# A change to a kernel

A Trainium2 kernel in raw Bass. Each change is traced through the code before it is run; then its result is given, and at the end why.

## The inputs

From the reference program:

~~~python
kernel_name = 'mk_conv_attn_hybrid_d2_conv_nhwc1024_r4_ac42e3'
~~~

The reference program's inputs, by name, type and shape:

~~~text
x: float32 [16, 16, 16, 256]
L0_conv_t: float32 [16]
L0_conv_weights1: float32 [16, 16, 16, 2]
L0_conv_ke_weights: float32 [4, 8, 32]
L0_conv_ke_bias: float32 [1, 1, 32]
L1_attn_W_q: float32 [256, 256]
L1_attn_W_k: float32 [256, 256]
L1_attn_W_v: float32 [256, 256]
L1_attn_W_o: float32 [256, 256]
L1_ffn_router_w: float32 [256, 8]
L1_ffn_w_fc: float32 [8, 256, 1024]
L1_ffn_w_proj: float32 [8, 1024, 256]
~~~

## The kernel

This version passes the check below. Parts that the changes do not touch are left out, as marked.

~~~python
from contextlib import ExitStack
import numpy as np
import concourse.bass as bass
from concourse import mybir
F32 = mybir.dt.float32
BF16 = mybir.dt.bfloat16
F32R = mybir.dt.float32r
I32 = mybir.dt.int32
ALU = mybir.AluOpType
ACT = mybir.ActivationFunctionType
AX_X = mybir.AxisListType.X
P = 128
B, HT, WI, D = 16, 16, 16, 256
TOK = B * HT * WI
SEQ = HT * WI
NT = TOK // P
DH = D // P
MODES = 16
MC = 2 * MODES
NG = WI * MC // P
HEADS, MIDCH = 4, 32
# ... lines 22 to 25 left out
E, DFF = 8, 1024
FC = DFF // P
PICKS = 2
PAIRS = B // 2
EARLY_PAIRS = PAIRS - 2
PT = NT // PAIRS
# ... lines 32 to 35 left out
ROW = D + E + 1
REGION = TOK + GS
LATE = 3
# ... lines 39 to 43 left out
TWO_PI = 2.0 * np.pi
PI_LOW = 3.1415925
def two_pi_parts():
    parts, rest = [], TWO_PI
# ... lines 48 to 53 left out
CONV_PARTS = (NG * WI * 2, NG * WI * 2, 3 * MC, DH * MC, P, 2)
# ... lines 55 to 58 left out
def constants():
# ... lines 60 to 73 left out
    half = MIDCH // 2
# ... lines 75 to 89 left out
def hybrid_block(nc, x_tok_d, x_ch_d, time_in_d, conv_in_d, w_in_d, attn_in_d, w_ffn_d, c_ident_d, c_idft_d, c_fill_d,
                 c_ids_d, c_numbers_d, out_d, slots_d):
    with ExitStack() as ctx:
# ... lines 93 to 113 left out
        def at(name, shape, dt=F32):
            return place("attention", name, shape, dt)
# ... lines 116 to 121 left out
        def sem(name):
            return ctx.enter_context(nc.semaphore(name))
# ... lines 124 to 134 left out
        mixr_w, mixi_w, masks, dft, group, bias = split(conv_in[:, :], CONV_PARTS)
# ... lines 136 to 138 left out
        idft = cv("idft", [MC, D])
        w_in = cv("w_in", [P, 4, DH, D])
# ... lines 141 to 165 left out
        x = at("x", [P, NT, D])
# ... lines 167 to 170 left out
        experts = experts.rearrange("p (n t e) -> p n t e", n=2, t=PT)
# ... lines 172 to 175 left out
        idft_parts = at("idft_parts", [3 * MC, D], F32R)
        ids = at("ids", [P, NT], I32)
        fill = place("sent", "fill", [P, 2, ROW])
        rows = place("sent", "rows", [P, NT, ROW])
        spec = at("spec", [MC, TOK])
        qk_w = at("qk_w", [P, DH, D])
        vo_w = at("vo_w", [P, DH, D])
# ... lines 183 to 188 stand in the diff
        g_t = at("g_t", [P, DH, SEQ])
        v_b = at("v_b", [P, 2, D])
        p_b = at("p_b", [P, 3 * P])
        p_t = at("p_t", [P, 3 * P])
        nmax = at("nmax", [P, 2])
        rsum = at("rsum", [P, 2])
        rinv = at("rinv", [P, 2])
        logits = at("logits", [P, PT, E])
        hot = at("hot", [P, PICKS, PT, E])
        cand = at("cand", [P, PT, E])
        rest = at("rest", [P, PT, E])
        best = at("best", [P, PICKS, PT])
        key = at("key", [P, PT])
        gap = at("gap", [P, PT])
        ratio = at("ratio", [P, PT])
        pick_w = at("pick_w", [P, PICKS, PT])
        part = at("part", [P, PICKS, PT, E])
        picked = at("picked", [P, PT, E])
        before = at("before", [P, PT, E])
        where = at("where", [P, PT, E])
        slot_f = at("slot_f", [P, PICKS, PT])
        slot = place("always", "slot", [P, PAIRS, PICKS, PT], I32)
# ... lines 211 to 219 left out
        w_ffn = place("weights", "w_ffn", [P, E, DH * DFF + FC * D])
# ... lines 221 to 223 left out
        pj_hi, pj_lo = (ff(n, [P, FC, D], F32R) for n in ("pj_hi", "pj_lo"))
        h_hi, h_lo = (ff(n, [P, FC, GS], F32R) for n in ("h_hi", "h_lo"))
        x_hi, x_lo = (ff(n, [P, DH, GS], F32R) for n in ("x_hi", "x_lo"))
        y = ff("y", [P, 2, D])
        psT1, psT2, psG, psV, psS, psP, psO, psI = banks = [ps(n) for n in (
            "psT1", "psT2", "psG", "psV", "psS", "psP", "psO", "psI")]
        ld_emb, ld_qkvo, ld_conv, ld_attn, ld_ident, ld_idft = (
            sem(n) for n in ("ld_emb", "ld_qkvo", "ld_conv", "ld_attn", "ld_ident", "ld_idft"))
        ld_x = [sem("ld_x_first"), sem("ld_x_rest")]
        ld_xc = [sem(f"ld_xc{c}") for c in range(CHUNKS)]
        emb_step, emb_ready, sin_ready, temb_mm, temb_step, temb_ready = (
            sem(n) for n in ("emb_step", "emb_ready", "sin_ready", "temb_mm", "temb_step", "temb_ready"))
        mix_built, wabs_step, wabs_ready, norm_mm, inv_step, inv_ready = (
            sem(n) for n in ("mix_built", "wabs_step", "wabs_ready", "norm_mm", "inv_step", "inv_ready"))
        qkvo_mm, qkvo_ready = sem("qkvo_mm"), sem("qkvo_ready")
        gn_step, gn_stats, gn_mm, gn_var, gn_sd, gn_rs, gn_done, gn_done_dve = (
            sem(n) for n in ("gn_step", "gn_stats", "gn_mm", "gn_var", "gn_sd", "gn_rs", "gn_done", "gn_done_dve"))
        dft_mm, z_ready, mix_mm, spec_ready = (sem(n) for n in ("dft_mm", "z_ready", "mix_mm", "spec_ready"))
# ... lines 242 to 249 stand in the diff
            sem(n) for n in ("mask_ready", "nmax_ready", "probs_ready", "pt_mm", "pt_ready", "pv_mm", "rinv_ready"))
        x2_ready, xn2_ready, t2_mm, xn2t_ready, r_mm, logits_ready = (
            sem(n) for n in ("x2_ready", "xn2_ready", "t2_mm", "xn2t_ready", "r_mm", "logits_ready"))
        power_ready = sem("power_ready")
        ld_route, ld_numbers, ids_ready, pick_step, ones_ready = (
            sem(n) for n in ("ld_route", "ld_numbers", "ids_ready", "pick_step", "ones_ready"))
        pool_passed, dve_passed, sp_passed, act_passed = (
            sem(n) for n in ("pool_passed", "dve_passed", "sp_passed", "act_passed"))
        top_step, gap_ready, ratio_ready, weights_ready, before_ready = (
            sem(n) for n in ("top_step", "gap_ready", "ratio_ready", "weights_ready", "before_ready"))
        where_mm, where_read, slot_step, slot_ready, x2_stored = (
            sem(n) for n in ("where_mm", "where_read", "slot_step", "slot_ready", "x2_stored"))
        scattered_early, scattered_ending = sem("scattered_early"), sem("scattered_ending")
        spec_lower = sem("spec_lower")
        wabs_summed, exp_loaded = sem("wabs_summed"), sem("exp_loaded")
        need_step, slots_complete, late_ready = sem("need_step"), sem("slots_complete"), sem("late_ready")
        rows_ready = sem("rows_ready")
        counts_mm, plan_step, plan_ready, filled_up, idle_stored = (
            sem(n) for n in ("counts_mm", "plan_step", "plan_ready", "filled_up", "idle_stored"))
        ld_w = sem("ld_w")
        xg_loaded, xg_t_mm, x_hi_ready, x_lo_ready, meta_read, up_mm, gelu_done, h_hi_ready, h_ready = (
            sem(n) for n in ("xg_loaded", "xg_t_mm", "x_hi_ready", "x_lo_ready", "meta_read", "up_mm", "gelu_done", "h_hi_ready", "h_ready"))
        fc_hi_ready, fc_lo_ready, pj_hi_ready, pj_lo_ready, down_mm, y_ready, id_ready, y_added = (
            sem(n) for n in ("fc_hi_ready", "fc_lo_ready", "pj_hi_ready", "pj_lo_ready", "down_mm", "y_ready", "id_ready", "y_added"))
# ... lines 274 to 276 left out
        def on(b):
            return not isinstance(b, int) or 0 <= b < B
        def later(b):
            return not isinstance(b, int) or b > 0
# ... lines 281 to 284 left out
        def slots_there(eng):
            eng.wait_ge(scattered_early, SENT * EARLY_PAIRS)
            eng.wait_ge(scattered_ending, SENT * (PAIRS - EARLY_PAIRS))
            eng.wait_ge(filled_up, 16 * E)
        def load_group(eng, g):
            at_row = eng.value_load(table[0:1, 1, bass.ds(g, 1)], min_val=0, max_val=IDLE_ROW)
            eng.dma_start(xg[:, :, :], slots_d[bass.ds(at_row, GS)].rearrange("(s p) r -> p s r", p=P)).then_inc(xg_loaded, 16)
# ... lines 292 to 296 left out
        SENT = 16 * PT * PICKS
        NORM_TILES = slice(0, 2), slice(2, 4)
        def ending(j):
            return j >= EARLY_PAIRS
        def counts_bank(j):
            return psG if ending(j) else psT2
        def g_on(g):
            return not isinstance(g, int) or 0 <= g < GROUPS
        def run_groups(eng, body):
            body(0, 0)
            pairs = (GROUPS - 2) // 2
            with eng.Fori(0, pairs) as i:
                body(i * 2 + 1, 1)
                body(i * 2 + 2, 0)
            for g in range(1 + 2 * pairs, GROUPS):
                body(g, g % 2)
        def on_pair(j):
# ... lines 314 to 320 stand in the diff
            sp.dma_start(time_in[:, :], time_in_d).then_inc(ld_emb, 16)
            sp.dma_start(conv_in[:, :], conv_in_d).then_inc(ld_conv, 16)
            for c in range(CHUNKS):
                n = TOK // CHUNKS
                sp.dma_start(xc[:, :, c * n:(c + 1) * n],
                             x_ch_d.rearrange("(h p) n -> p h n", p=P)[:, :, c * n:(c + 1) * n]).then_inc(ld_xc[c], 16)
# ... lines 327 to 330 left out
            for n, at in enumerate((slice(0, NT // 4), slice(NT // 4, NT))):
# ... lines 332 to 336 left out
            sp.dma_start(slots_d[IDLE_ROW:IDLE_ROW + GS].rearrange("(s p) r -> p s r", p=P), fill[:, :, :]).then_inc(idle_stored, 16)
            sp.dma_start(out_d[TOK:TOK + GS].rearrange("(s p) d -> p s d", p=P), fill[:, :, 0:D]).then_inc(x2_stored, 16)
# ... lines 339 to 344 left out
            with sp.Fori(0, B) as b:
                sp.wait_ge(x2_ready, b * 2 + 2)
                sp.dma_start(out_d[bass.ds(b * SEQ, SEQ)].rearrange("(s p) d -> p s d", p=P),
                             x[:, bass.ds(b * 2, 2), :]).then_inc(x2_stored, 16)
            sp.wait_ge(plan_ready, 2)
            for e in range(E):
                at_row = sp.value_load(tail[0:1, e:e + 1], min_val=e * REGION, max_val=e * REGION + TOK)
                sp.dma_start(slots_d[bass.ds(at_row, GS)].rearrange("(s p) r -> p s r", p=P),
# ... lines 353 to 370 left out
        def _(pool):
# ... lines 372 to 375 left out
            for src, dst, m in ((mixr_w, mix_r, 0), (mixi_w, mix_i, 1)):
                for g in range(NG):
                    nc.gpsimd.tensor_tensor(
                        dst[:, g], src[:, g].unsqueeze(2).broadcast_to([P, WI, MODES, 2]),
                        masks[:, m].rearrange("p (a x c) -> p a x c", a=1, c=2).broadcast_to([P, WI, MODES, 2]),
                        ALU.mult).then_inc(mix_built, 1)
            pool.wait_ge(wabs_summed, 1)
            nc.gpsimd.tensor_tensor(
                mix_abs[:, :], wabs_sum[:, :].rearrange("p (o x c) -> p o x c", x=1, c=1).broadcast_to([P, WI, MODES, 2]),
                masks[:, 2].rearrange("p (a x c) -> p a x c", a=1, c=2).broadcast_to([P, WI, MODES, 2]),
                ALU.mult).then_inc(mix_built, 1)
# ... lines 387 to 392 left out
            nc.gpsimd.tensor_tensor(idft_parts[MC:2 * MC, :], idft[:, :], idft_parts[0:MC, :].bitcast(F32),
                                    ALU.subtract).then_inc(idft_ready, 1)
# ... lines 395 to 397 left out
            def rsqrt(b, norm):
                t = NORM_TILES[norm]
                pool.wait_ge(var_ready[norm], b + 1)
                nc.gpsimd.tensor_tensor(rs[:, t], rs[:, t], power[:, t], ALU.pow).then_inc(rs_ready[norm], 1)
            def split_spec(b):
                this = spec[:, bass.ds(b * SEQ, SEQ)]
                pool.wait_ge(idft_mm, b)
                gate()
                nc.gpsimd.tensor_copy(spec_parts[0:MC, :], this).then_inc(spec_upper, 1)
                pool.wait_ge(spec_upper, b + 1)
                gate()
                nc.gpsimd.tensor_tensor(spec_parts[2 * MC:, :], this, spec_parts[0:MC, :].bitcast(F32),
# ... lines 410 to 440 stand in the diff
            run_attention(pool, pool_slot)
            def add(g):
                if later(g):
                    pool.wait_ge(y_added, g * 32)
                pool.wait_ge(meta_read, g * 2 + 2)
                gate()
                nc.gpsimd.tensor_copy(add_id[:, :], slot_id[:, bass.ds(g, 1), :]).then_inc(id_ready, 1)
# ... lines 448 to 450 left out
                for s in range(2):
                    nc.gpsimd.indirect_dma_start(
                        out_d, bass.IndirectOffsetOnAxis(ap=add_id[:, s:s + 1], axis=0), y[:, s, :], None,
                        compute_op=ALU.add).then_inc(y_added, 16)
            def proj_lower(g):
                e = pool.value_load(table[0:1, 0, bass.ds(g, 1)], min_val=0, max_val=E - 1)
                for a in range(2):
                    pool.wait_ge(pj_hi_ready, g * 2 + a + 1)
                    nc.gpsimd.tensor_tensor(
                        pj_lo[:, 4 * a:4 * a + 4, :],
                        w_ffn[:, bass.ds(e, 1), (2 + a) * DFF:(3 + a) * DFF].rearrange("p a (c d) -> p (a c) d", d=D),
                        pj_hi[:, 4 * a:4 * a + 4, :].bitcast(F32), ALU.subtract).then_inc(pj_lo_ready, 1)
# ... lines 463 to 473 left out
        def _(act):
# ... lines 475 to 480 left out
            for c in range(CHUNKS):
# ... lines 482 to 484 left out
                for n in range(CT if c < CHUNKS - 1 else CT // 2):
                    tile = gn_tile(c, n)
                    nc.scalar.activation(tile, tile, ACT.Identity, scale=grs[:, c, n:n + 1],
                                         bias=gnb[:, c, n:n + 1]).then_inc(gn_done, 1)
            act.wait_ge(temb_ready, 1)
            nc.scalar.activation(tpow[:, :], tabs[:, :], ACT.Exp, scale=-1.0).then_inc(exp_loaded, 1)
# ... lines 491 to 493 left out
            def copy(out, src, done, **kw):
                nc.scalar.activation(out, src, ACT.Copy, **kw).then_inc(done, 1)
            def normed_in(b):
                act.wait_ge(t1_mm, b + 1)
                if later(b):
                    act.wait_ge(s_mm, b)
                copy(xn_t[:, :, :], psT1[:, :], xnt_ready)
            def keys_in(b):
                act.wait_ge(g_mm, b + 1)
                copy(g_t[:, :, :], psG[:, :], gt_ready, scale=float(D) ** -0.5)
            def router_in(b):
                act.wait_ge(t2_mm, b + 1)
                if later(b):
                    act.wait_ge(r_mm, b)
                copy(xn2_t[:, :, :], psT2[:, :], xn2t_ready)
            def probs_out(b):
                act.wait_ge(pt_mm, b + 1)
                if later(b):
                    act.wait_ge(pv_mm, b)
                copy(p_t[:, :], psP[:, 0:3 * P], pt_ready)
            def values(b):
                act.wait_ge(v_mm, b + 1)
                if later(b):
                    act.wait_ge(pv_mm, b)
                copy(v_b[:, :, :], psV[:, :], v_ready)
            def pick_ratio(j):
                act.wait_ge(gap_ready, j + 1)
                if later(j):
                    act.wait_ge(weights_ready, j)
                nc.scalar.activation(ratio[:, :], gap[:, :], ACT.Exp).then_inc(ratio_ready, 1)
            def softmax(b):
                act.wait_ge(nmax_ready, b + 1)
                if later(b):
                    act.wait_ge(pt_mm, b)
                    act.wait_ge(rinv_ready, b)
                nc.scalar.activation(p_b[:, 0:P], psS[:, 0:P], ACT.Exp, bias=nmax[:, 0:1],
                                     accum_out=rsum[:, 0:1]).then_inc(probs_ready, 1)
                nc.scalar.activation(p_b[:, P:3 * P], psS[:, P:3 * P], ACT.Exp, bias=nmax[:, 1:2],
                                     accum_out=rsum[:, 1:2]).then_inc(probs_ready, 1)
# ... lines 533 to 555 stand in the diff
            def fc_upper(g, par):
                e = expert_of(g)
                landed = act.value_load(table[0:1, 2, bass.ds(g, 1)], min_val=16, max_val=16 * E)
                if not isinstance(g, int) or g > 1:
                    act.wait_ge(up_mm, g * 4 - 4)
                act.wait_ge(ld_w, landed)
                for a in range(DH):
                    copy(fc_hi[par][:, a, :], w_ffn[:, bass.ds(e, 1), a * DFF:(a + 1) * DFF].rearrange("p a f -> p (a f)"),
                         fc_hi_ready)
            def proj_upper(g, a):
                e = expert_of(g)
                if later(g):
                    act.wait_ge(down_mm, g * 2 + a - 1)
                copy(pj_hi[:, 4 * a:4 * a + 4, :],
                     w_ffn[:, bass.ds(e, 1), (2 + a) * DFF:(3 + a) * DFF].rearrange("p a (c d) -> p (a c) d", d=D),
                     pj_hi_ready)
            def x_upper(g):
                act.wait_ge(xg_t_mm, g + 1)
                if later(g):
# ... lines 575 to 579 left out
            def outputs(g):
                act.wait_ge(down_mm, g * 2 + 2)
                if later(g):
                    act.wait_ge(y_added, g * 32)
                for s, bank in enumerate((psP, psO)):
                    nc.scalar.activation(y[:, s, :], bank[:, 0:D], ACT.Copy,
                                         scale=slot_w[:, bass.ds(g, 1), s]).then_inc(y_ready, 1)
# ... lines 587 to 606 left out
            act.wait_ge(scattered_early, SENT * EARLY_PAIRS)
# ... lines 608 to 619 left out
        def _(dve):
# ... lines 621 to 639 left out
            v.scalar_tensor_tensor(a, a, angles[:, 1:2], near, ALU.mult, ALU.add).then_inc(emb_ready, 1)
            dve.wait_ge(ld_conv, 16)
            flat = mixr_w[:, :, :, :].rearrange("p g o c -> p (g o) c")
            v.tensor_tensor(sq[:, :, :], flat, flat, ALU.mult).then_inc(wabs_step, 1)
            dve.wait_ge(wabs_step, 1)
            v.tensor_tensor(wsq[:, :], sq[:, :, 0], sq[:, :, 1], ALU.add).then_inc(wabs_step, 1)
            def time_weights():
# ... lines 647 to 651 left out
                v.tensor_tensor(tsq[:, :, :], temb[:, :, :], temb[:, :, :], ALU.mult).then_inc(temb_step, 1)
# ... lines 653 to 664 left out
            def gn_moments(c):
# ... lines 666 to 669 left out
                gn_link(v.tensor_tensor(gsq[:, c, :], mean, mean, ALU.mult))
                v.tensor_tensor(var, var, gsq[:, c, :], ALU.add).then_inc(gn_stats, 1)
            def gn_variance(c):
                dve.wait_ge(gn_mm, c + 1)
                gn_link(v.tensor_copy(ggm[:, c, :, :], psO[:, 0:2 * CT]))
                gn_link(v.tensor_tensor(gsq[:, c, :], ggm[:, c, :, 0], ggm[:, c, :, 0], ALU.mult))
                gn_link(v.tensor_tensor(gvar[:, c, :], ggm[:, c, :, 1], gsq[:, c, :], ALU.subtract))
                v.tensor_scalar(gvar[:, c, :], gvar[:, c, :], GN_EPS, None, ALU.add).then_inc(gn_var, 1)
            def gn_scale(c):
                dve.wait_ge(gn_sd, c + 1)
                gn_link(v.reciprocal(grs[:, c, :], gsd[:, c, :]))
                v.scalar_tensor_tensor(gnb[:, c, :], ggm[:, c, :, 0], -1.0, grs[:, c, :], ALU.mult, ALU.mult).then_inc(gn_rs, 1)
# ... lines 682 to 698 left out
            for n in range(CT // 2, CT):
                tile = gn_tile(CHUNKS - 1, n)
                v.tensor_scalar(tile, tile, ggm[:, CHUNKS - 1, n, 0:1], grs[:, CHUNKS - 1, n:n + 1], ALU.subtract,
                                ALU.mult).then_inc(gn_done_dve, 1)
# ... lines 703 to 705 left out
            for g in range(NG):
                dve.wait_ge(dft_mm, g + 1)
                for z, c in ((zr, 0), (zi, 1)):
                    v.tensor_tensor(z[:, g, :, :], banks[g][:, 0:B * HT],
                                    temb[:, c:c + 1, :].broadcast_to([P, B, HT]), ALU.mult).then_inc(z_ready, 1)
            dve.wait_ge(inv_ready, 1)
            for o in range(WI):
# ... lines 713 to 716 left out
                v.tensor_tensor(spec[:, :].rearrange("p (b t o) -> p b t o", b=B, o=WI)[:, :, :, o],
                                banks[4 + og][quarter, 0:B * HT],
                                inv[quarter, og * HT:(og + 1) * HT].unsqueeze(1).broadcast_to([32, B, HT]),
                                ALU.mult).then_inc(spec_ready, 1)
            def tiles_of(b):
                return x[:, bass.ds(b * 2, 2), :]
            def conv_out(b):
                dve.wait_ge(idft_mm, b + 1)
                v.tensor_tensor(tiles_of(b), psI[:, :], tiles_of(b), ALU.add).then_inc(x1_ready, 1)
            def sums_inverse(b):
                dve.wait_ge(probs_ready, b * 2 + 2)
                v.reciprocal(rinv[:, :], rsum[:, :]).then_inc(rinv_ready, 1)
            def attn_out(b):
                dve.wait_ge(pv_mm, b + 1)
                dve.wait_ge(rinv_ready, b + 1)
                x_in = tiles_of(b)
                for s in range(2):
                    v.scalar_tensor_tensor(x_in[:, s, :], psO[:, s * D:(s + 1) * D], rinv[:, s:s + 1], x_in[:, s, :],
                                           ALU.mult, ALU.add).then_inc(x2_ready, 1)
# ... lines 736 to 752 stand in the diff
                    dve.wait_ge(probs_ready, b * 2)
                v.tensor_reduce(nmax[:, 0:1], psS[:, 0:P], AX_X, ALU.max, negate=True)
# ... lines 755 to 775 stand in the diff
                    then(v.tensor_reduce(key[:, :], cand[:, :, :], AX_X, ALU.max))
# ... lines 777 to 783 stand in the diff
                assert count[0] == STEPS
            def count_picks(j):
                if later(j):
                    dve.wait_ge(where_mm, j)
                    v.tensor_tensor(before[:, 0], before[:, PT - 1], picked[:, PT - 1], ALU.add).then_inc(before_ready, 1)
                else:
                    v.memset(before[:, 0], 0.0).then_inc(before_ready, 1)
                dve.wait_ge(before_ready, j * (PT + 1) + 1)
                v.tensor_tensor(picked[:, :, :], hot[:, 0], hot[:, 1], ALU.add).then_inc(before_ready, 1)
                for t in range(1, PT):
                    dve.wait_ge(before_ready, j * (PT + 1) + t + 1)
                    v.tensor_tensor(before[:, t], before[:, t - 1], picked[:, t - 1], ALU.add).then_inc(before_ready, 1)
            def weigh(j):
                STEPS = 5
                count = [0]
                def then(ins):
                    count[0] += 1
                    ins.then_inc(pick_step, 1)
                    dve.wait_ge(pick_step, j * STEPS + count[0])
# ... lines 803 to 805 left out
                then(v.tensor_tensor(pick_w[:, 1, :], ratio[:, :], pick_w[:, 0, :], ALU.mult))
                v.tensor_tensor(part[:, 0], hot[:, 0], wide(pick_w[:, 0, :]), ALU.mult).then_inc(pick_step, 1)
                count[0] += 1
                then(v.tensor_tensor(part[:, 1], hot[:, 1], wide(pick_w[:, 1, :]), ALU.mult))
                assert count[0] == STEPS
                v.tensor_tensor(rows[:, j * PT:(j + 1) * PT, ROW_W:ROW_W + E], part[:, 0], part[:, 1], ALU.add).then_inc(weights_ready, 1)
                dve.wait_ge(weights_ready, j + 1)
            def find_slots(j):
                dve.wait_ge(where_mm, j + 1)
                v.tensor_tensor(where[:, :, :], counts_bank(j)[:, WHERE:WHERE + PT * E], experts[:, 1], ALU.add).then_inc(where_read, 1)
                dve.wait_ge(where_read, j + 1)
                for n in range(PICKS):
                    v.tensor_tensor(part[:, n], hot[:, n], where[:, :, :], ALU.mult).then_inc(slot_step, 1)
                dve.wait_ge(slot_step, j * 3 + 2)
                v.tensor_reduce(slot_f[:, :, :], part[:, :, :, :], AX_X, ALU.add).then_inc(slot_step, 1)
                dve.wait_ge(slot_step, j * 3 + 3)
                v.tensor_copy(slot[:, j], slot_f[:, :, :]).then_inc(slot_ready, 1)
            def need_of_first():
                v.tensor_scalar(need[:, :], where[:, 0, 0:1], float(GS), -1.0,
                                ALU.is_ge, ALU.mult).then_inc(need_step, 1)
                dve.wait_ge(need_step, 1)
# ... lines 827 to 856 stand in the diff
                    for s in range(2):
                        alone(x2_ready, k * 2 + s - 1)
# ... lines 859 to 880 stand in the diff
            dve.wait_ge(spec_upper, 1)
            v.tensor_tensor(spec_parts[2 * MC:, :], spec[:, 0:SEQ], spec_parts[0:MC, :].bitcast(F32),
                            ALU.subtract).then_inc(spec_lower, 1)
            dve.wait_ge(ld_x[0], 16)
            run_attention(dve, dve_slot)
            plan_steps = [0]
# ... lines 887 to 891 left out
            step(v.tensor_tensor(before[:, 0], before[:, PT - 1], picked[:, PT - 1], ALU.add))
# ... lines 893 to 898 left out
            step(v.tensor_scalar(n_groups, n_slots, 1.0 / GS, 127.5 / GS, ALU.mult, ALU.add))
            step(v.tensor_scalar(n_groups, n_groups, MAGIC, None, ALU.add))
            step(v.tensor_scalar(n_groups, n_groups, MAGIC, None, ALU.subtract))
            step(v.tensor_tensor_scan(ends, ones, n_groups, 0.0, ALU.mult, ALU.add))
# ... lines 903 to 905 left out
            step(v.tensor_tensor(past_end[:, :, :], past[:, :, :], all_ends, ALU.mult))
            step(v.tensor_reduce(plan[:, 0, :], past[:, :, :], AX_X, ALU.add))
            step(v.tensor_reduce(plan[:, 1, :], past_end[:, :, :], AX_X, ALU.max))
            step(v.tensor_tensor(plan[:, 1, :], numbers[:, :, 0], plan[:, 1, :], ALU.subtract))
            step(v.tensor_scalar(plan[:, 2, :], plan[:, 0, :], float(E), float(GS), ALU.is_lt, ALU.mult))
            step(v.tensor_tensor(plan[:, 1, :], plan[:, 1, :], plan[:, 2, :], ALU.mult))
            step(v.scalar_tensor_tensor(plan[:, 1, :], plan[:, 0, :], float(REGION), plan[:, 1, :], ALU.mult, ALU.add))
# ... lines 913 to 915 left out
            step(v.tensor_scalar(plan[:, 2, :], plan[:, 3, :], float(E - LATE), float(-E), ALU.is_ge, ALU.mult))
            step(v.scalar_tensor_tensor(plan[:, 2, :], plan[:, 3, :], float(LATE), plan[:, 2, :], ALU.add, ALU.add))
            step(v.tensor_copy(table[:, 0, :], plan[:, 2, :]))
            step(v.tensor_scalar(plan[:, 3, :], plan[:, 3, :], 16.0, 16.0, ALU.mult, ALU.add))
            v.tensor_copy(table[:, 2, :], plan[:, 3, :]).then_inc(plan_ready, 1)
            for n in range(LATE - 1):
                first = ends[:, E - LATE + n - 1:E - LATE + n]
                step(v.tensor_scalar(behind_f[:, n:n + 1], first, 1.0, float(LATE_BEHIND[n]), ALU.max, ALU.min))
            step(v.tensor_scalar(behind_f[:, :], behind_f[:, :], 16.0, None, ALU.mult))
            v.tensor_copy(late_need[:, :], behind_f[:, :]).then_inc(late_ready, 1)
            def expert_of(g):
                return dve.value_load(table[0:1, 0, bass.ds(g, 1)], min_val=0, max_val=E - 1)
            def lower(out, whole, upper, done):
                v.tensor_tensor(out, whole, upper.bitcast(F32), ALU.subtract).then_inc(done, 1)
            def fc_lower(g, par, e):
                for a in range(DH):
                    dve.wait_ge(fc_hi_ready, g * 2 + a + 1)
                    lower(fc_lo[par][:, a, :], w_ffn[:, bass.ds(e, 1), a * DFF:(a + 1) * DFF].rearrange("p a f -> p (a f)"),
# ... lines 934 to 943 left out
            def slot_meta(g):
                at = dve.value_load(table[0:1, 3, bass.ds(g, 1)], min_val=0, max_val=E - 1) + ROW_W
                alone(xg_loaded, g * 16 + 16)
                v.tensor_copy(slot_w[:, bass.ds(g, 1), :].rearrange("p a s -> p s a"), xg[:, :, bass.ds(at, 1)]).then_inc(meta_read, 1)
                v.tensor_copy(slot_id[:, bass.ds(g, 1), :].rearrange("p a s -> p s a"),
# ... lines 949 to 968 left out
        def _(pe):
# ... lines 970 to 973 left out
            mm(psT1[:, HT:2 * HT], temb_iw[:, :], emb[:, :], start=True, stop=True).then_inc(temb_mm, 1)
# ... lines 975 to 1027 left out
            def idft_of(b):
                pe.wait_ge(spec_upper_act, b + 1)
                pe.wait_ge(spec_lower, b + 1)
                if later(b):
                    pe.wait_ge(x1_ready, b)
                for s in range(2):
                    ins = mm(psI[:, s * D:(s + 1) * D], spec_parts[:, s * P:(s + 1) * P], idft_parts[:, :], start=True, stop=True)
                ins.then_inc(idft_mm, 1)
            def transposes(b, rows_in, bank, ready, done, bank_read, pairs_read=None):
                pe.wait_ge(ready, b * 2 + 2)
                if later(b):
                    pe.wait_ge(bank_read, b)
                if pairs_read is not None:
                    pe.wait_ge(where_read, pairs_read)
                for hh in range(DH):
                    for s in range(2):
                        ins = nc.tensor.transpose(bank[:, hh * SEQ + s * P:hh * SEQ + (s + 1) * P],
                                                  rows_in[:, s, hh * P:(hh + 1) * P], ident[:, :])
                ins.then_inc(done, 1)
            def query_keys(b):
                pe.wait_ge(xnt_ready, b + 1)
                if later(b):
# ... lines 1050 to 1055 left out
            def values(b):
                pe.wait_ge(xnt_ready, b + 1)
                if later(b):
                    pe.wait_ge(v_ready, b)
                for s in range(2):
                    for hh in range(DH):
                        ins = mm(psV[:, s * D:(s + 1) * D], xn_t[:, hh, s * P:(s + 1) * P], vo_w[:, hh, :],
                                 start=(hh == 0), stop=(hh == DH - 1))
                ins.then_inc(v_mm, 1)
            def route(b):
                pe.wait_ge(xn2t_ready, b + 1)
                for s in range(2):
                    for hh in range(DH):
                        ins = mm(psT2[:, s * E:(s + 1) * E], xn2_t[:, hh, s * P:(s + 1) * P],
                                 router[:, hh, :], start=(hh == 0), stop=(hh == DH - 1))
                ins.then_inc(r_mm, 1)
            def count_before(j):
                pe.wait_ge(before_ready, (j + 1) * (PT + 1))
                if ending(j):
                    pe.wait_ge(gt_ready, B)
                    pe.wait_ge(where_read, j)
                bank = counts_bank(j)[:, WHERE:WHERE + PT * E]
                mm(bank, counting[:, 0, :], picked[:, :, :], start=True, stop=False)
                mm(bank, counting[:, 1, :], before[:, :, :], start=False, stop=True).then_inc(where_mm, 1)
            def scores(b):
                pe.wait_ge(gt_ready, b + 1)
                if later(b):
                    pe.wait_ge(probs_ready, b * 2)
                for s in range(2):
                    block = psS[:, s * P:(2 * s + 1) * P]
                    q = [g_t[:, hh, s * P:(s + 1) * P] for hh in range(DH)]
                    keys = [xn_t[:, hh, 0:(s + 1) * P] for hh in range(DH)]
                    mm(block, q[0], keys[0], start=True, stop=False)
                    mm(block[:, s * P:(s + 1) * P], ident_16[:, :], causal_16[:, :], start=False, stop=False)
                    ins = mm(block, q[1], keys[1], start=False, stop=True)
                ins.then_inc(s_mm, 1)
            def probs_t(b):
                pe.wait_ge(probs_ready, b * 2 + 2)
                if later(b):
                    pe.wait_ge(pt_ready, b)
                for n in range(3):
                    ins = nc.tensor.transpose(psP[:, n * P:(n + 1) * P], p_b[:, n * P:(n + 1) * P], ident[:, :])
                ins.then_inc(pt_mm, 1)
            def attend(b):
                pe.wait_ge(pt_ready, b + 1)
                pe.wait_ge(v_ready, b + 1)
                if later(b):
                    pe.wait_ge(x2_ready, b * 2)
# ... lines 1104 to 1134 stand in the diff
            pe.wait_ge(mask_ready, 2)
            run_attention(pe, pe_slot)
            pe.wait_ge(plan_step, 1)
            pe.wait_ge(where_read, PAIRS)
            mm(psS[:, 0:E], counting[:, 1, :], before[:, 0], start=True, stop=True).then_inc(counts_mm, 1)
            def three(w_hi, w_lo, m_hi, m_lo):
                return (w_hi, m_hi), (w_hi, m_lo), (w_lo, m_hi)
            def x_transposes(g):
                pe.wait_ge(xg_loaded, g * 16 + 16)
                if later(g):
# ... lines 1145 to 1150 left out
            def up(g, par):
                pe.wait_ge(x_lo_ready, g + 1)
                pe.wait_ge(fc_lo_ready, g * 2 + 2)
                for f in range(FC):
                    c = f // 2
                    if f % 2 == 0 and later(g):
# ... lines 1157 to 1165 left out
            def down(g):
                if later(g):
                    pe.wait_ge(y_ready, g * 2)
                for f in range(FC):
# ... lines 1170 to 1173 left out
                    for s, bank in enumerate((psP, psO)):
                        for n, (w, m) in enumerate(three(h_hi, h_lo, pj_hi, pj_lo)):
                            ins = mm(bank[:, 0:D], w[:, f, s * P:(s + 1) * P], m[:, f, :],
# ... lines 1177 to 1186 left out
def laid_out(i):
    f = {n: np.asarray(a) for n, a in i.items()}
    flat = f["x"].reshape(TOK, D)
    w = f["L0_conv_weights1"]
    swapped = w[..., ::-1]
    mixr = np.stack([w, swapped], axis=3)
    mixi = np.stack([swapped, w], axis=3)
    def rows(a):
# ... lines 1195 to 1203 left out
    bias = np.broadcast_to(kb[None, :, None, :], (4, MODES, 2, 2)).reshape(P, 2)
    w_fc = f["L1_ffn_w_fc"].reshape(E, DH, P, DFF).transpose(0, 2, 1, 3).reshape(E, P, DH * DFF)
    w_proj = f["L1_ffn_w_proj"].reshape(E, FC, P, D).transpose(0, 2, 1, 3).reshape(E, P, FC * D)
    w_ffn = np.concatenate([w_fc, w_proj], axis=2)
# ... lines 1208 to 1232 left out
~~~

## The check

Each version is built for the chip and then run in the instruction-level simulator with its race detector on. The run must end, and the outputs must be finite and agree with the reference within bounds. A version can fail by a data race, a semaphore race, a deadlock, NaN or inf, wrong values, a read of memory that it has not written, or a refusal by the build. The simulator fills memory that was never written with NaN and refuses most reads of bytes that still belong to an earlier tile. The race detector takes semaphore waits and drains, with what follows from them, as order. Queue order serves between TensorE's matmuls and transposes, except in the row-tile case below; on another engine it does not order a compute instruction's write after an earlier compute instruction's read, whatever the distance. It also counts as data races, when nothing orders them, two engines on one PSUM bank and 32-partition quadrant, reads included; two matmuls from different row tiles of one tiling mode into one bank and quadrant; and two Pool instructions in which different Q7 cores both read or both write the same 16 partitions, the cores being counted from each operand's start partition. A wait on an engine's compute instruction covers its earlier compute instructions. Most reads of SBUF or PSUM bytes last written under another tensor's name are refused, padding included.

## Change 1, to the kernel above

~~~diff
--- before.py
+++ after.py
@@ -183,6 +183,7 @@
         st = at("st", [P, 4, 6])
         mv = at("mv", [P, 4, 2])
         rs = at("rs", [P, 4])
+        shift = at("shift", [P, 4])
         xn = at("xn", [P, 2, D])
         xn_t = at("xn_t", [P, DH, SEQ])
         xn2_t = at("xn2_t", [P, DH, SEQ])
@@ -242,8 +243,8 @@
         idft_step, idft_ready = sem("idft_step"), sem("idft_ready")
         spec_upper, spec_upper_act, idft_mm, x1_ready, xn_ready = (
             sem(n) for n in ("spec_upper", "spec_upper_act", "idft_mm", "x1_ready", "xn_ready"))
-        stats_ready, mv_ready, var_ready, rs_ready = (
-            [sem(f"{n}{norm}") for norm in (1, 2)] for n in ("stats_ready", "mv_ready", "var_ready", "rs_ready"))
+        stats_ready, mv_ready, var_ready, rs_ready, shift_ready = (
+            [sem(f"{n}{norm}") for norm in (1, 2)] for n in ("stats_ready", "mv_ready", "var_ready", "rs_ready", "shift_ready"))
         t1_mm, xnt_ready, g_mm, gt_ready, v_mm, v_ready, s_mm = (
             sem(n) for n in ("t1_mm", "xnt_ready", "g_mm", "gt_ready", "v_mm", "v_ready", "s_mm"))
         mask_ready, nmax_ready, probs_ready, pt_mm, pt_ready, pv_mm, rinv_ready = (
@@ -314,7 +315,7 @@
             return 0 <= j < PAIRS
         def run_attention(eng, body):
             for k in range(-1, B + 6):
-                body(k, k % 2, (k - 4) // 2)
+                body(k)
         block = ctx.enter_context(nc.Block())
         @block.sync
         def _(sp):
@@ -410,31 +411,29 @@
                                         ALU.subtract).then_inc(spec_lower, 1)
                 pool.wait_ge(spec_lower, b + 1)
                 gate()
-            def scatter(b, s):
+            def scatter(b, s, n):
                 j, t = b // 2, 2 * b + s
                 pool.wait_ge(xn2_ready, t + 1)
                 pool.wait_ge(weights_ready, j + 1)
                 pool.wait_ge(slot_ready, j + 1)
                 gate()
-                done = scattered_ending if ending(j) else scattered_early
-                for n in range(PICKS):
-                    nc.gpsimd.indirect_dma_start(
-                        slots_d, bass.IndirectOffsetOnAxis(ap=slot[:, j, n, t % PT:t % PT + 1], axis=0), rows[:, t, :],
-                        None).then_inc(done, 16)
-            def pool_slot(k, odd, j):
-                first = k == -1
-                if first:
+                nc.gpsimd.indirect_dma_start(
+                    slots_d, bass.IndirectOffsetOnAxis(ap=slot[:, j, n, t % PT:t % PT + 1], axis=0), rows[:, t, :],
+                    None).then_inc(scattered_ending if ending(j) else scattered_early, 16)
+            def pool_slot(k):
+                if on(k + 2):
                     split_spec(k + 2)
                 if on(k + 1):
                     rsqrt(k + 1, 0)
-                if on(k + 2) and not first:
-                    split_spec(k + 2)
                 if on(k - 6):
-                    scatter(k - 6, 1)
+                    scatter(k - 6, 1, 0)
+                    scatter(k - 6, 1, 1)
+                if on(k - 5):
+                    scatter(k - 5, 0, 0)
                 if on(k - 1):
                     rsqrt(k - 1, 1)
                 if on(k - 5):
-                    scatter(k - 5, 0)
+                    scatter(k - 5, 0, 1)
             pool.wait_ge(ld_route, 16 * 2)
             nc.gpsimd.tensor_copy(rows[:, :, ROW_ID].bitcast(I32), ids[:, :]).then_inc(ids_ready, 1)
             pool.wait_ge(ids_ready, 1)
@@ -533,23 +532,39 @@
             def upper_spec(b):
                 act.wait_ge(idft_mm, b)
                 copy(spec_parts[MC:2 * MC, :], spec[:, bass.ds(b * SEQ, SEQ)], spec_upper_act)
-            def act_slot(k, odd, j):
+            def normalise(b, norm, out, ready):
+                act.wait_ge(shift_ready[norm], b + 1)
+                x_in = x[:, b * 2:b * 2 + 2, :]
+                for s in range(2):
+                    n = NORM_TILES[norm].start + s
+                    nc.scalar.activation(out[:, s, 0:D], x_in[:, s, :], ACT.Identity, scale=rs[:, n:n + 1],
+                                         bias=shift[:, n:n + 1]).then_inc(ready, 1)
+            def normalise_in(b):
+                if later(b):
+                    act.wait_ge(t1_mm, b)
+                normalise(b, 0, xn, xn_ready)
+            def act_slot(k):
+                odd, j = k % 2, (k - 4) // 2
+                if on(k - 1):
+                    softmax(k - 1)
                 if odd and on_pair(j):
                     pick_ratio(j)
-                if on(k):
-                    normed_in(k)
-                if on(k - 1):
-                    softmax(k - 1)
                 if on(k - 2):
-                    router_in(k - 2)
-                if on(k - 1):
-                    probs_out(k - 1)
+                    normalise(k - 2, 1, rows[:, 2 * k - 4:2 * k - 2, :], xn2_ready)
                 if on(k):
                     keys_in(k)
                 if on(k + 2):
                     upper_spec(k + 2)
+                if on(k - 1):
+                    probs_out(k - 1)
+                if on(k + 1):
+                    normalise_in(k + 1)
                 if on(k):
                     values(k)
+                if on(k - 2):
+                    router_in(k - 2)
+                if on(k + 1):
+                    normed_in(k + 1)
             run_attention(act, act_slot)
             def expert_of(g):
                 return act.value_load(table[0:1, 0, bass.ds(g, 1)], min_val=0, max_val=E - 1)
@@ -736,17 +751,17 @@
             def variances(b, norm):
                 t = NORM_TILES[norm]
                 alone(stats_ready[norm], b + 1)
+                if later(b):
+                    dve.wait_ge(xn_ready if norm == 0 else xn2_ready, b * 2)
                 for n in range(t.start, t.stop):
                     ins = v.bn_aggr(mv[:, n, :], st[:, n, :])
                 ins.then_inc(mv_ready[norm], 1)
                 dve.wait_ge(mv_ready[norm], b + 1)
                 v.tensor_scalar(rs[:, t], mv[:, t, 1], LN_EPS, None, ALU.add).then_inc(var_ready[norm], 1)
-            def normed(b, first, out, ready):
-                x_in = tiles_of(b)
-                for s in range(2):
-                    n = first + s
-                    v.tensor_scalar(out[:, s, 0:D], x_in[:, s, :], mv[:, n, 0:1], rs[:, n:n + 1],
-                                    ALU.subtract, ALU.mult).then_inc(ready, 1)
+            def shifts(b, norm):
+                t = NORM_TILES[norm]
+                dve.wait_ge(rs_ready[norm], b + 1)
+                v.scalar_tensor_tensor(shift[:, t], mv[:, t, 0], -1.0, rs[:, t], ALU.mult, ALU.mult).then_inc(shift_ready[norm], 1)
             def highest(b):
                 dve.wait_ge(s_mm, b + 1)
                 if later(b):
@@ -755,21 +770,19 @@
                 v.tensor_reduce(nmax[:, 1:2], psS[:, P:3 * P], AX_X, ALU.max, negate=True).then_inc(nmax_ready, 1)
             def wide(a):
                 return a.unsqueeze(2).broadcast_to([P, PT, E])
-            def logits_in(b, half, where_too):
+            def logits_in(b, half):
                 dve.wait_ge(r_mm, b + 1)
-                if where_too is not None:
-                    dve.wait_ge(where_mm, where_too + 1)
                 v.tensor_copy(logits[:, 2 * half:2 * half + 2, :], psT2[:, 0:2 * E]).then_inc(logits_ready, 1)
-            def pick(j):
+            def pick(j, choices):
                 STEPS = 11
-                count = [0]
+                count = [0 if choices[0] == 0 else 6]
                 def then(ins):
                     count[0] += 1
                     ins.then_inc(top_step, 1)
                     dve.wait_ge(top_step, j * STEPS + count[0])
-                left = logits[:, :, :]
+                left = logits[:, :, :] if choices[0] == 0 else rest[:, :, :]
                 dve.wait_ge(logits_ready, j * 2 + 2)
-                for n in range(PICKS):
+                for n in choices:
                     then(v.tensor_reduce(best[:, n, :], left, AX_X, ALU.max))
                     then(v.tensor_tensor(cand[:, :, :], left, wide(best[:, n, :]), ALU.is_equal))
                     then(v.tensor_tensor(cand[:, :, :], cand[:, :, :], experts[:, 0], ALU.mult))
@@ -777,7 +790,9 @@
                     then(v.tensor_tensor(hot[:, n], cand[:, :, :], wide(key[:, :]), ALU.is_equal))
                     if n == 0:
                         then(v.scalar_tensor_tensor(rest[:, :, :], hot[:, 0], -3e38, left, ALU.mult, ALU.add))
-                        left = rest[:, :, :]
+                if choices[-1] == 0:
+                    assert count[0] == 6
+                    return
                 if later(j):
                     dve.wait_ge(ratio_ready, j)
                 v.tensor_tensor(gap[:, :], best[:, 1, :], best[:, 0, :], ALU.subtract).then_inc(gap_ready, 1)
@@ -827,30 +842,35 @@
                 v.tensor_scalar(need[:, :], need[:, :], 2.0, None, ALU.add).then_inc(need_step, 1)
                 dve.wait_ge(need_step, 2)
                 v.tensor_copy(first_need[:, :], need[:, :]).then_inc(need_step, 1)
-            def dve_slot(k, odd, j):
-                if isinstance(k, int) and (k + 1) * 2 == NT // 4:
+            def dve_slot(k):
+                odd, j = k % 2, (k - 4) // 2
+                if (k + 1) * 2 == NT // 4:
                     dve.wait_ge(ld_x[1], 16)
                 if on(k + 1):
                     conv_out(k + 1)
-                if on(k - 1):
-                    sums_inverse(k - 1)
-                if on(k + 1):
                     alone(x1_ready, k + 2)
                     x_in = tiles_of(k + 1)
                     for s in range(2):
                         ins = v.bn_stats(st[:, s, :], x_in[:, s, :])
                     ins.then_inc(stats_ready[0], 1)
                     variances(k + 1, 0)
+                if on(k - 1):
+                    sums_inverse(k - 1)
+                if on_pair(j):
+                    if odd:
+                        find_slots(j)
+                        if j == EARLY_PAIRS:
+                            need_of_first()
+                    else:
+                        pick(j, (0,))
+                if on(k + 1):
+                    shifts(k + 1, 0)
                 if on_pair(j):
                     if odd:
                         weigh(j)
                     else:
-                        pick(j)
-                if on(k + 1):
-                    dve.wait_ge(rs_ready[0], k + 2)
-                    if later(k + 1):
-                        dve.wait_ge(t1_mm, k + 1)
-                    normed(k + 1, 0, xn, xn_ready)
+                        pick(j, (1,))
+                        count_picks(j)
                 if on(k - 1):
                     attn_out(k - 1)
                     x_in = tiles_of(k - 1)
@@ -859,22 +879,12 @@
                         ins = v.bn_stats(st[:, 2 + s, :], x_in[:, s, :])
                     ins.then_inc(stats_ready[1], 1)
                     variances(k - 1, 1)
-                if ending(j) and odd and on_pair(j):
-                    find_slots(j)
-                    if j == EARLY_PAIRS:
-                        need_of_first()
-                if on(k - 2):
-                    logits_in(k - 2, odd, j if odd and on_pair(j) and not ending(j) else None)
-                if on_pair(j):
-                    if not odd:
-                        count_picks(j)
-                    elif not ending(j):
-                        find_slots(j)
-                if on(k - 1):
-                    dve.wait_ge(rs_ready[1], k)
-                    normed(k - 1, 2, rows[:, 2 * k - 2:2 * k, :], xn2_ready)
                 if on(k):
                     highest(k)
+                if on(k - 1):
+                    shifts(k - 1, 1)
+                if on(k - 2):
+                    logits_in(k - 2, odd)
             dve.wait_ge(spec_ready, WI)
             v.tensor_copy(spec_parts[0:MC, :], spec[:, 0:SEQ]).then_inc(spec_upper, 1)
             v.tensor_copy(spec_parts[MC:2 * MC, :], spec[:, 0:SEQ]).then_inc(spec_upper_act, 1)
@@ -1104,31 +1114,32 @@
                 mm(psO[:, 0:D], p_t[:, 0:P], v_b[:, 0, :], start=True, stop=True)
                 mm(psO[:, D:2 * D], p_t[:, P:2 * P], v_b[:, 0, :], start=True, stop=False)
                 mm(psO[:, D:2 * D], p_t[:, 2 * P:3 * P], v_b[:, 1, :], start=False, stop=True).then_inc(pv_mm, 1)
-            def pe_slot(k, odd, j):
-                if isinstance(k, int) and k == 0:
+            def pe_slot(k):
+                odd, j = k % 2, (k - 4) // 2
+                if on(k + 1):
+                    idft_of(k + 1)
+                if k == -1:
                     fold(wv, wo_t, psP)
                     pe.wait_ge(qkvo_ready, 2)
-                if on(k):
-                    transposes(k, xn, psT1, xn_ready, t1_mm, xnt_ready)
-                if on(k + 1):
-                    idft_of(k + 1)
-                if odd and on_pair(j) and ending(j):
-                    count_before(j)
-                if on(k - 2):
-                    transposes(k - 2, rows[:, 2 * k - 4:2 * k - 2, :], psT2, xn2_ready, t2_mm, logits_ready, None if odd or not on_pair(j - 1) else j)
                 if on(k):
                     query_keys(k)
                 if on(k - 1):
                     probs_t(k - 1)
+                if on(k):
+                    values(k)
+                if on(k - 1):
+                    attend(k - 1)
+                if on(k - 2):
+                    transposes(k - 2, rows[:, 2 * k - 4:2 * k - 2, :], psT2, xn2_ready, t2_mm, logits_ready,
+                               min((k - 3) // 2, EARLY_PAIRS) if k >= 5 else None)
+                if on(k):
+                    scores(k)
+                if on(k + 1):
+                    transposes(k + 1, xn, psT1, xn_ready, t1_mm, xnt_ready)
                 if on(k - 2):
                     route(k - 2)
-                if odd and on_pair(j) and not ending(j):
+                if not odd and on_pair(j):
                     count_before(j)
-                if on(k - 1):
-                    attend(k - 1)
-                if on(k):
-                    values(k)
-                    scores(k)
             pe.wait_ge(ld_qkvo, 16)
             pe.wait_ge(spec_ready, 4)
             fold(wq, wk, psS)
~~~

### Trace

1. The diff, in order.
- New tile `shift` [P,4]; new semaphore pair `shift_ready`; `body(k)` now takes only k.
- Pool: scatter is split per pick, and `split_spec` moves to the slot start.
- ACT: takes over `normalise` for both norms (buffers `xn`, `rows`); the slot order changes, with `normed_in(k+1)` and `router_in(k-2)` at the end.
- DVE: `variances` gains a wait on `xn_ready`/`xn2_ready`, and `normed` becomes `shifts`. `logits_in` loses `where_mm`. `pick` is split in two, and `find_slots` and `count_picks` move.
- PE: `transposes(k+1)` now runs one slot ahead, `count_before(j)` moves to the end of even slots, and the `where_read` argument changes.

2. First trips: is there a cycle?
- k=-1: PE issues `idft_of(0)` (DVE's preamble gives `spec_upper_act` 1 and `spec_lower` 1), the fold, then `transposes(0)` waiting for `xn_ready` 2. DVE runs `conv_out(0)`, variance and `shifts(0,0)` with `rs_ready[0]` 1 from Pool. Pool first waits `idft_mm` 1, which exists. ACT does `upper_spec(1)`, `normalise_in(0)` and `normed_in(0)` on `t1_mm` 1.
- k=0: PE needs `spec_upper_act` 2 and `spec_lower` 2, both from slot -1, and `x1_ready` 1. `scores(0)` needs `gt_ready` 1 from ACT's `keys_in(0)`. `transposes(1)` needs `xn_ready` 4, from ACT after `t1_mm` 1 and `shift_ready[0]` 2. No cycle.
- The producer of `qkvo_ready` is left out, but PE's sequence `idft_of(0)`, then fold, is the same as before.

3. Middle trip k=5, j=0. ACT `softmax(4)` needs `nmax_ready` 5 from slot 4. `pick_ratio(0)` needs `gap_ready` 1 from slot 4. `normalise(3,1)` needs `shift_ready[1]` 4 from slot 4. PE `transposes(3)` waits `where_read` 1, given by DVE's `find_slots(0)` early in slot 5. That needs `where_mm` 1, from `count_before(0)` in PE slot 4. Pool's `scatter(0,0,0)` needs `slot_ready` 1 and `weights_ready` 1; DVE reaches both before `variances(4,1)`, and the `rsqrt(6,0)` they sit behind or around is already issued. Slot 5 advances.

4. Last trips. `ending(6)` at k=16 waits `gt_ready` 16 (ACT slot 15) and `where_read` 6 (DVE slot 15). k=17 passes `min(7, 6)` = 6. `count_before(7)` at k=18 waits `where_read` 7 from slot 17. All are reachable.

5. New operands. `shift` is written by `scalar_tensor_tensor` from `mv` and `rs` after `rs_ready[norm] >= b+1`, and ACT reads it after `shift_ready[norm] >= b+1`. Can `shifts(b)` overwrite it while ACT still reads b-1? `variances(b)` earlier on DVE waits `xn_ready`/`xn2_ready >= b*2`, which closes `shift`, and also `rs` through `var_ready`. Both are [P,1] fp32 pointer operands, which ACT accepts. The x arithmetic x·rs − mean·rs matches the old normalisation.

6. `xn` and `xn_t`. `normalise_in(b)` waits `t1_mm` b before rewriting `xn`. `normed_in(b)` waits `s_mm` b; PE issues `query_keys`, `values` and `scores` of b-1 before that increment, and matmuls complete in program order as the Trainium skill's TensorE page states. `xn_t` is safe.

7. `pick` split: the first half makes 6 steps and the second starts from `count = [6]`. `rest` survives between them, since only `shifts(k+1,0)` intervenes. `logits_ready` 2j+2 was reached in slot 2j+3, and `logits_in(2j+2)` comes only at the slot end. The counts match `STEPS = 11`.

8. Bank psT2. It holds the transposes (all 512 columns), the router output in columns 0:2E and, for j < `EARLY_PAIRS` = 6, the counts: `return psG if ending(j) else psT2`. The removed line is `dve.wait_ge(where_mm, where_too + 1)` in `logits_in`. Does something replace it?
 Slot k=4, j=0. PE tail: `route(2)` raises `r_mm` to 3, then `count_before(0)` waits `before_ready >= PT+1` = 5 and, not ending, nothing else; it writes psT2 at `WHERE`.
 DVE slot 4: `count_picks(0)` raises `before_ready` to 5, then `attn_out(3)` waits `pv_mm` 4, `highest(4)` waits `s_mm` 5, `shifts(3,1)` waits `rs_ready[1]` 4, and `logits_in(2)` waits `r_mm` 3 and reads `psT2[:, 0:2 * E]`.

9. Does any of those waits cover the count matmuls? `pv_mm` 4, `s_mm` 5 and `r_mm` 3 all belong to PE instructions issued before `count_before(0)`. DVE's first wait on `where_mm` 1 is in `find_slots(0)`, slot 5, after the read. In the other direction, PE would need `logits_ready` 3 before the counts; its wait for that is in `transposes(3)`, slot 5. Could `before_ready` 5 carry it? It is incremented before `logits_in(2)` on DVE, so it does not. The read and the two matmuls are unordered.

10. Disjoint columns do not help: the Trainium skill's PSUM page says a TensorE write and a VectorE access to one bank and quadrant collide even at different addresses. Both use 128 partitions. The same pair recurs at k=6, 8, ... 14. For j=6 and 7 the counts go to psG, so those are free of it.

11. Remaining psT2 accesses: `transposes(k-2)` waits `logits_ready` k-2 and `where_read`; from k=5 this covers each `find_slots` read of the prior pair. `router_in` finishes before `route`, through `xn2t_ready`. In odd slots no count is issued, so `logits_in` is alone with the bank there until the next transposes wait for it.

12. Weighing: no deadlock appears on the printed lines, operands are legal, and values would be right in the simulator's order. The unordered pair, `count_before(0)` writing psT2 against `logits_in(2)` reading it, exists on every schedule because no semaphore links them. The forecast is a PSUM bank data race, first met in slot k=4.

Verdict before the run: it fails with a data race (chance of passing: 4 in 100).

### Result

The version failed with a data race.

~~~text
PsumBankConflict: PSUM bank conflict (core 0): DVE READ(psT2) and the earlier PE WRITE(psT2) both use PSUM bank 1, partitions 0-31, and nothing orders them: the earlier instruction is PE instruction #270 and engine DVE is only synchronized with PE instructions through #268.
Prior Instruction I-4533 :  PE Matmult out=[dt.float32@psT2_set+64:[[512, 128], [1, 32]]] in=[dt.float32@before_123_set:[[32, 128], [1, 32]], dt.float32@attn_in_87_set+384:[[592, 128], [1, 128]]] start_tensor_calc=False stop_tensor_calc=True tile_size=(128, 128) tile_position=(0, 0)  update:S[where_mm]++1
Current Instruction I-2791 : DVE TensorCopy wait:S[r_mm]>=3 out=[dt.float32@logits_112_set:[[32, 128], [1, 16]]] in=[dt.float32@psT2_set:[[512, 128], [1, 16]]]  update:S[logits_ready]++1
~~~

## Trying a fix

Steps 8 and 9 found it: PE #270, updating `where_mm`, is `count_before(0)`'s second matmul. The DVE read is `logits_in(2)`, whose `r_mm` 3 reaches only `route(2)`, #268. The repair makes that read wait for `where_mm` in each early even slot.

~~~diff
--- before.py
+++ after.py
@@ -885,4 +885,6 @@
                     shifts(k - 1, 1)
                 if on(k - 2):
+                    if not odd and on_pair(j) and not ending(j):
+                        dve.wait_ge(where_mm, j + 1)
                     logits_in(k - 2, odd)
             dve.wait_ge(spec_ready, WI)
~~~

In slots 4 to 14 the psT2 read now follows both count matmuls. `count_picks(j)` releases those earlier on DVE, so the wait adds no cycle, and the router columns keep their data, as in the original order. Slots 16 and 18 use psG. The remaining risk is a later race, perhaps involving left-out helpers such as `gate` and `alone`, or a memory reuse after attention; the printed waits show none, so passing is likely. Chance of passing: 84 in 100.

The patched version passed the check.

The pass confirms that ordering the `logits_in` copy after the counts cures the fault; the patched version was not run on a chip. The wait stands only where `count_before(j)` writes psT2. It gives up overlap between that copy and the two count matmuls, which the shared bank forbids anyway, and keeps the rest of the change. Making `count_before(j)` wait for `logits_ready` before its matmuls would be another place.

## Why change 1 failed

The deciding rule is stated by the message and by the Trainium skill's PSUM page: two engines must not use one bank and quadrant at once, even at different addresses. Before the change the counts ran in odd slots, and `where_too` protected the read there; the move to even slots needed an order there as well, from that wait or from one on PE. On a chip an overlap raises `PSUM_COLLISION` and can corrupt the read; whether the timings would meet was not run.

The trace in hindsight. The forecast was right. Steps 8 and 9 decided it, and both hold: no wait on DVE before the read reaches the counts. Recounted: PT = 32/8 = 4, so `before_ready` 5; the even slots 4 to 14 carry j = 0 to 5; `pick` makes 6 + 5 = 11 steps. Step 2 rested on left-out lines for the producer of `qkvo_ready`. The patched version settles the doubts about deadlock, `shift` reuse and the `pick` split as far as the check goes, since it keeps all of them.

To carry over. When a schedule change moves matmuls that share a PSUM bank with another engine's read, recheck which slots now hold both and that every matmul into the bank and quadrants of the read is ordered either before the read or after it, not only the one whose columns it reads.
